# Clock-warming matmuls in the first recurrent layer's loop and the clearing of the PSUM bank that accumulates early attention

A Trainium2 kernel in raw Bass, reviewed for correctness before it was run.

## The reference

~~~python
import numpy as np
import jax
import jax.numpy as jnp
def _softmax(x, axis=-1):
    return jax.nn.softmax(x, axis=axis)
def _gelu(x):
    return jax.nn.gelu(x, approximate=True)
def _silu(x):
    return jax.nn.silu(x)
def _sigmoid(x):
    return jax.nn.sigmoid(x)
def _layernorm(x, axis=-1, eps=1e-05):
    m = jnp.mean(x, axis=axis, keepdims=True)
    v = jnp.var(x, axis=axis, keepdims=True)
    return (x - m) / jnp.sqrt(v + eps)
def _scatter_add(tgt, idx, src, axis=0):
    return tgt.at[idx].add(src)
def _segment_sum(src, seg, n):
    return jax.ops.segment_sum(src, seg, n)
kernel_name = 'mk_adaln_attn_ffn_d1_seqx_r8_466056'
def setup_inputs(seed: int=0):
    np.random.seed(seed)
    _w = jnp.asarray
    def _rec_inputs():
        import jax
        import jax.numpy as jnp
        _rk = jax.random.key(seed)
        x = -0.0003929 + 0.9999 * jax.random.normal(jax.random.fold_in(_rk, 1), (16, 128, 128), jnp.float32)
        _lenS = 128 - jax.random.randint(jax.random.fold_in(_rk, 7), (16,), 0, max(1, 128 // 4) + 1, jnp.int32)
        _lenS2 = 128 - jax.random.randint(jax.random.fold_in(_rk, 8), (16,), 0, max(1, 128 // 4) + 1, jnp.int32)
        cond_1024 = 0.00513981 + 1.0024 * jax.random.normal(jax.random.fold_in(_rk, 11), (16, 128), jnp.float32)
        return (x, cond_1024)
    x, cond_1024 = _rec_inputs()
    def _L0_cond_setup():
        import jax, jax.numpy as jnp
        import numpy as np
        D = 128
        H = 128
        key = jax.random.key(seed)
        k1, k2, k3, k4 = jax.random.split(key, 4)
        x = jax.random.normal(k1, (32, 64, D), dtype=jnp.float32)
        h0 = jax.random.normal(k2, (32, H), dtype=jnp.float32)
        Wx = jax.random.normal(k3, (D, 4 * H), dtype=jnp.float32) / jnp.sqrt(float(D))
        Wh = jax.random.normal(k4, (H, 4 * H), dtype=jnp.float32) / jnp.sqrt(float(H))
        b = jnp.zeros((4 * H,), dtype=jnp.float32)
        return {'x': x, 'h0': h0, 'Wx': Wx, 'Wh': Wh, 'b': b}
    _L0_cond_all = _L0_cond_setup()
    _L0_cond_in = {k: v for k, v in _L0_cond_all.items() if k in ('Wx', 'Wh', 'b')}
    del _L0_cond_all
    def _L0_attn_setup():
        import jax, jax.numpy as jnp
        import numpy as np
        import math
        IN_DIM = 128
        LATENT_DIM = 32
        OUT_DIM = 128
        def _kaiming(key, fan_out, fan_in):
            std = math.sqrt(2.0 / fan_in)
            return jax.random.normal(key, (fan_out, fan_in), dtype=jnp.float32) * std
        key = jax.random.key(seed)
        kx, kt, kp, kg = jax.random.split(key, 4)
        x = jax.random.normal(kx, (8, 512, IN_DIM), dtype=jnp.float32)
        W_theta = _kaiming(kt, LATENT_DIM, IN_DIM)
        W_phi = _kaiming(kp, LATENT_DIM, IN_DIM)
        W_g = _kaiming(kg, OUT_DIM, IN_DIM)
        return {'x': x, 'W_theta': W_theta, 'W_phi': W_phi, 'W_g': W_g}
    _L0_attn_all = _L0_attn_setup()
    _L0_attn_in = {k: v for k, v in _L0_attn_all.items() if k in ('W_theta', 'W_phi', 'W_g')}
    del _L0_attn_all
    def _L0_cond2_setup():
        import jax, jax.numpy as jnp
        import numpy as np
        import math
        N, T, D, H = (64, 64, 128, 128)
        key = jax.random.key(seed)
        k1, k2, k3, k4 = jax.random.split(key, 4)
        x = jax.random.normal(k1, (N, T, D), dtype=jnp.float32)
        h0 = jax.random.normal(k2, (N, H), dtype=jnp.float32)
        Wx = jax.random.normal(k3, (D, 4 * H), dtype=jnp.float32) / math.sqrt(D)
        Wh = jax.random.normal(k4, (H, 4 * H), dtype=jnp.float32) / math.sqrt(H)
        b = jnp.zeros((4 * H,), dtype=jnp.float32)
        return {'x': x, 'h0': h0, 'Wx': Wx, 'Wh': Wh, 'b': b}
    _L0_cond2_all = _L0_cond2_setup()
    _L0_cond2_in = {k: v for k, v in _L0_cond2_all.items() if k in ('Wx', 'Wh', 'b')}
    del _L0_cond2_all
    def _L0_ffn_setup():
        import jax, jax.numpy as jnp
        import numpy as np
        HIDDEN = 128
        INTER = 512
        key = jax.random.key(seed)
        k1, k2, k3, k4, k5 = jax.random.split(key, 5)
        hidden_states = jax.random.normal(k1, (4, 256, HIDDEN), dtype=jnp.float32)
        W1 = jax.random.normal(k2, (HIDDEN, INTER), dtype=jnp.float32) * (1.0 / np.sqrt(HIDDEN))
        b1 = jax.random.normal(k3, (INTER,), dtype=jnp.float32) * 0.02
        W2 = jax.random.normal(k4, (INTER, HIDDEN), dtype=jnp.float32) * (1.0 / np.sqrt(INTER))
        b2 = jax.random.normal(k5, (HIDDEN,), dtype=jnp.float32) * 0.02
        return {'hidden_states': hidden_states, 'W1': W1, 'b1': b1, 'W2': W2, 'b2': b2}
    _L0_ffn_all = _L0_ffn_setup()
    _L0_ffn_in = {k: v for k, v in _L0_ffn_all.items() if k in ('W1', 'b1', 'W2', 'b2')}
    del _L0_ffn_all
    return {'x': x, 'cond_1024': cond_1024, 'L0_cond_Wx': _L0_cond_in['Wx'], 'L0_cond_Wh': _L0_cond_in['Wh'], 'L0_cond_b': _L0_cond_in['b'], 'L0_attn_W_theta': _L0_attn_in['W_theta'], 'L0_attn_W_phi': _L0_attn_in['W_phi'], 'L0_attn_W_g': _L0_attn_in['W_g'], 'L0_cond2_Wx': _L0_cond2_in['Wx'], 'L0_cond2_Wh': _L0_cond2_in['Wh'], 'L0_cond2_b': _L0_cond2_in['b'], 'L0_ffn_W1': _L0_ffn_in['W1'], 'L0_ffn_b1': _L0_ffn_in['b1'], 'L0_ffn_W2': _L0_ffn_in['W2'], 'L0_ffn_b2': _L0_ffn_in['b2']}
def reference(x, cond_1024, L0_cond_Wx, L0_cond_Wh, L0_cond_b, L0_attn_W_theta, L0_attn_W_phi, L0_attn_W_g, L0_cond2_Wx, L0_cond2_Wh, L0_cond2_b, L0_ffn_W1, L0_ffn_b1, L0_ffn_W2, L0_ffn_b2):
    import jax
    import jax.numpy as jnp
    def _L0_cond_ref(x, h0, Wx, Wh, b):
        import jax, jax.numpy as jnp
        import numpy as np
        D = 128
        H = 128
        Hdim = h0.shape[1]
        x_proj = jnp.einsum('ntd,df->ntf', x, Wx) + b
        def step(carry, xp_t):
            prev_h, prev_c = carry
            h_bar = xp_t + prev_h @ Wh
            i = jax.nn.sigmoid(h_bar[:, 0:Hdim])
            f = jax.nn.sigmoid(h_bar[:, Hdim:2 * Hdim])
            o = jax.nn.sigmoid(h_bar[:, 2 * Hdim:3 * Hdim])
            g = jnp.tanh(h_bar[:, 3 * Hdim:4 * Hdim])
            next_c = f * prev_c + i * g
            next_h = o * jnp.tanh(next_c)
            return ((next_h, next_c), next_h)
        c0 = jnp.zeros_like(h0)
        xs = jnp.swapaxes(x_proj, 0, 1)
        _, hs = jax.lax.scan(step, (h0, c0), xs)
        return jnp.swapaxes(hs, 0, 1)
    def _L0_attn_ref(x, W_theta, W_phi, W_g):
        import jax, jax.numpy as jnp
        import numpy as np
        import math
        IN_DIM = 128
        LATENT_DIM = 32
        OUT_DIM = 128
        def _kaiming(key, fan_out, fan_in):
            std = math.sqrt(2.0 / fan_in)
            return jax.random.normal(key, (fan_out, fan_in), dtype=jnp.float32) * std
        theta_x = jnp.einsum('bnf,lf->bnl', x, W_theta)
        phi_x = jnp.einsum('bnf,lf->bnl', x, W_phi)
        fun_g_x = jnp.einsum('bnf,of->bno', x, W_g)
        scale = 1.0 / math.sqrt(IN_DIM)
        att = jnp.einsum('bnl,bml->bnm', theta_x, phi_x) * scale
        return jnp.einsum('bnm,bmo->bno', att, fun_g_x)
    def _L0_cond2_ref(x, h0, Wx, Wh, b):
        import jax, jax.numpy as jnp
        import numpy as np
        import math
        N, T, D, H = (64, 64, 128, 128)
        Hdim = h0.shape[1]
        c0 = jnp.zeros_like(h0)
        xW = jnp.einsum('ntd,dk->tnk', x, Wx) + b
        def step(carry, xw_t):
            prev_h, prev_c = carry
            a = xw_t + prev_h @ Wh
            i = jax.nn.sigmoid(a[:, :Hdim])
            f = jax.nn.sigmoid(a[:, Hdim:2 * Hdim])
            o = jax.nn.sigmoid(a[:, 2 * Hdim:3 * Hdim])
            g = jnp.tanh(a[:, 3 * Hdim:])
            next_c = f * prev_c + i * g
            next_h = o * jnp.tanh(next_c)
            return ((next_h, next_c), next_h)
        _, hs = jax.lax.scan(step, (h0, c0), xW)
        return jnp.transpose(hs, (1, 0, 2))
    def _L0_ffn_ref(hidden_states, W1, b1, W2, b2):
        import jax, jax.numpy as jnp
        import numpy as np
        HIDDEN = 128
        INTER = 512
        h = jax.nn.relu(jnp.einsum('bsh,hi->bsi', hidden_states, W1) + b1)
        return jnp.einsum('bsi,ih->bsh', h, W2) + b2
    x = x + _L0_attn_ref(_L0_cond_ref(x, cond_1024, L0_cond_Wx, L0_cond_Wh, L0_cond_b), L0_attn_W_theta, L0_attn_W_phi, L0_attn_W_g)
    x = x + _L0_ffn_ref(_L0_cond2_ref(x, cond_1024, L0_cond2_Wx, L0_cond2_Wh, L0_cond2_b), L0_ffn_W1, L0_ffn_b1, L0_ffn_W2, L0_ffn_b2)
    return x
_drawn_inputs = setup_inputs
def setup_inputs(seed=0):
    import zlib
    import numpy as np
    out = dict(_drawn_inputs(seed))
    spreads = {'L0_cond_b': (0.0, 0.1), 'L0_cond2_b': (0.0, 0.294)}
    factors = {'L0_ffn_b1': 4.233, 'L0_ffn_b2': 2.885}
    for name, (base, spread) in spreads.items():
        noise = np.random.default_rng([zlib.crc32(name.encode()), seed]).standard_normal(out[name].shape)
        drawn = base * np.exp(spread * noise) if base else spread * noise
        out[name] = jnp.asarray(drawn.astype(out[name].dtype))
    for name, factor in factors.items():
        out[name] = (out[name] * factor).astype(out[name].dtype)
    return out
~~~

## The kernel before

This version failed with a data race:

~~~text
PsumBankConflict: PSUM bank conflict (core 0): Activation READ(bankU) and the earlier PE WRITE(bankU) both use PSUM bank 5, partitions 0-31, and nothing orders them: the earlier instruction is PE instruction #63 and engine Activation is only synchronized with PE instructions through #61. Two engines may not access one 2048-byte PSUM bank within the same 32-partition quadrant at the same time, reads included and whether or not their bytes overlap (here partitions 0-127 on PE and 0-127 on Activation): the bank is one single-ported RAM per partition and the hardware does not arbitrate. On trn2 the NEFF runs to completion and NRT reports TRAINIUM_NC_ERROR_TYPE_PSUM_COLLISION (NRT_EXEC_COMPLETED_WITH_ERR, code 1004), a colliding read can return corrupted data and a colliding Activation or DVE write is mostly dropped; measured for every pairing of a PE write, an Activation read or write and a DVE read or write in one block, clean across quadrants and across banks. Order the two with a semaphore wait, or put them on different banks. (neuron-cc's scheduler fences such pairs, in a pass concourse does not run; Tile serializes the accesses to each PSUM bank.)
Prior Instruction I-331 :  PE Matmult out=[dt.float32@bankU_set:[[512, 128], [1, 512]]] in=[dt.bfloat16@warm_x_set:[[512, 128], [1, 512]], dt.bfloat16@warm_w_set:[[128, 128], [1, 128]]] start_tensor_calc=True stop_tensor_calc=True tile_size=(128, 128) tile_position=(0, 0) 
[cut]
~~~

~~~python
import math
from contextlib import ExitStack
import concourse.bass as bass
from concourse import mybir
def build(nc, x, cond, l1_wx, l1_wh, l1_b, w_theta, w_phi, w_g,
          l2_wx, l2_wh, l2_b, f_w1, f_b1, f_w2, f_b2, out):
    f32 = mybir.dt.float32
    bf16 = mybir.dt.bfloat16
    f16 = mybir.dt.float16
    ALU = mybir.AluOpType
    ACT = mybir.ActivationFunctionType
    NB, T, D = x.shape
    H = D
    LAT = w_theta.shape[0]
    P = 128
    CH = P // NB
    NCH = T // CH
    ITER = NCH // 2
    STEPS = 2 * CH
    NJ = f_w1.shape[1] // P
    WARM1 = [2, 1, 1, 1, 1, 1, 1, 3]
    WARM2 = [1, 1, 1, 2, 1, 1, 2, 2]
    GI, GF, GO, GG = range(4)
    GATES = [GF, GG, GI, GO]
    GINNER = [GG, GI]
    H_UNIT = 2.0 ** 15
    SC_OUT = 1.0 / math.sqrt(D)
    ctx = ExitStack()
    with ctx:
        def sb(name, shape, dt=f32):
            return ctx.enter_context(nc.sbuf_tensor(name, shape, dt))
        def ps(name):
            return ctx.enter_context(nc.psum_tensor(name, [P, 512], f32))
        def sem(name):
            return ctx.enter_context(nc.semaphore(name))
        x_rows = sb("x_rows", [P, 2, D])
        xT = sb("xT", [P, NCH + 1, P])
        x2T = sb("x2T", [P, NCH + 1, P])
        xin = sb("xin", [P, 2, P])
        xres = sb("xres", [P, 2, P])
        ident = sb("ident", [P, P])
        wx = [sb(f"wx{n}", [P, 4 * H]) for n in (1, 2)]
        wh = [sb(f"wh{n}", [P, 4 * H]) for n in (1, 2)]
        bias = [sb(f"bias{n}", [P, 4]) for n in (1, 2)]
        cond_rows = sb("cond_rows", [NB, H])
        h0 = sb("h0", [P, NB])
        wh_parts = [sb(f"wh_parts{n}", [P, 3, 4 * H], bf16) for n in (1, 2)]
        wh_rest = [sb(f"wh_rest{n}", [P, 4 * H]) for n in (1, 2)]
        whf = [sb(f"whf{n}", [P, H]) for n in (1, 2)]
        wtp = sb("wtp", [P, 2, D])
        wg_rows = sb("wg_rows", [P, D])
        proj = sb("proj", [P, 2, D])
        w1 = sb("w1", [P, NJ * P])
        w2 = sb("w2", [P, NJ, D])
        b1 = sb("b1", [P, NJ])
        b2 = sb("b2", [P, D])
        fgate = sb("fgate", [P, NB])
        ogate = sb("ogate", [P, NB])
        scan = sb("scan", [P, 98])
        h_hi = sb("h_hi", [P, STEPS, NB], f16)
        h_lo = sb("h_lo", [P, STEPS, NB], f16)
        warm = sb("warm", [P, 1])
        warm_w = sb("warm_w", [P, P], bf16)
        warm_x = sb("warm_x", [P, 512], bf16)
        zeros = sb("zeros", [P, 2 * P], bf16)
        ring = sb("ring", [P, STEPS, NB])
        hist = sb("hist", [P, NCH, P])
        rows = sb("rows", [P, 2, 2 * D])
        rows_t = sb("rows_t", [P, NB, 2 * D])
        rows0 = sb("rows0", [P, D])
        proj_at = sb("proj_at", [P, D])
        queries = sb("queries", [P, 2 * P])
        batch_of = sb("batch_of", [NB, P])
        same_batch = sb("same_batch", [P, 2 * P])
        scores = sb("scores", [P, 2 * P])
        p_batch = sb("p_batch", [P, NB, D])
        relu = sb("relu", [P, NJ, P])
        y_sb = sb("y_sb", [P, 2, D])
        gibank = [ps("gibank0"), ps("gibank1")]
        fobank = [ps("fobank0"), ps("fobank1")]
        cell = ps("cell")
        bankU, bankV, bankY = ps("bankU"), ps("bankV"), ps("bankY")
        c_scan, tanhc = cell[:, 0:3 * NB], cell[:, 3 * NB:4 * NB]
        c_psum = c_scan.rearrange("p (b k) -> p b k", k=3)[:, :, 2]
        scan_mul, scan_add = scan[:, 0:3 * NB], scan[:, 3 * NB + 1:6 * NB + 1]
        gi_slots = scan[:, 2:6 * NB + 2].rearrange("p (g b k) -> p g b k", g=2, k=3)[:, :, :, 0]
        fc_slots = scan_add.rearrange("p (b k) -> p b k", k=3)[:, :, 2]
        ident_ready = sem("ident_ready")
        weights2_loaded = sem("weights2_loaded")
        cond_loaded = sem("cond_loaded")
        rows_loaded = [sem("rows_loaded0"), sem("rows_loaded1")]
        x_transposed = sem("x_transposed")
        xT_kept = sem("xT_kept")
        cond_transposed = sem("cond_transposed")
        wtp_cleared = sem("wtp_cleared")
        attn_w_loaded = sem("attn_w_loaded")
        proj_ready = sem("proj_ready")
        consts_ready = sem("consts_ready")
        scan_set = sem("scan_set")
        wx_ready = sem("wx_ready")
        wh_ready = sem("wh_ready")
        bias_ready = sem("bias_ready")
        gate_banks_opened = sem("gate_banks_opened")
        seeded = [sem("seeded1"), sem("seeded2")]
        wx1_loaded = sem("wx1_loaded")
        wh1_loaded = sem("wh1_loaded")
        bias1_loaded = sem("bias1_loaded")
        set2_ready = sem("set2_ready")
        h0_kept = sem("h0_kept")
        rows_kept = sem("rows_kept")
        f_ready = [sem("f_ready1"), sem("f_ready2")]
        gi_ready = [sem("gi_ready1"), sem("gi_ready2")]
        o_ready = [sem("o_ready1"), sem("o_ready2")]
        f_done = [sem("f_done1"), sem("f_done2")]
        gi_done = [sem("gi_done1"), sem("gi_done2")]
        tanh_done = [sem("tanh_done1"), sem("tanh_done2")]
        fc_done = [sem("fc_done1"), sem("fc_done2")]
        c_cleared = sem("c_cleared")
        c_ready = [sem("c_ready1"), sem("c_ready2")]
        h_ready = [sem("h_ready1"), sem("h_ready2")]
        hi_ready = [sem("hi_ready1"), sem("hi_ready2")]
        lo_ready = [sem("lo_ready1"), sem("lo_ready2")]
        parts_ready = [sem("parts_ready1"), sem("parts_ready2")]
        hist_done = sem("hist_done")
        rows_ready = sem("rows_ready")
        rows_moved = [sem("rows_moved0"), sem("rows_moved1")]
        outer_ready = sem("outer_ready")
        p_kept = sem("p_kept")
        late_attn_ready = sem("late_attn_ready")
        batch_ready = sem("batch_ready")
        queries_ready = sem("queries_ready")
        queries_kept = sem("queries_kept")
        scores_ready = sem("scores_ready")
        scores_kept = sem("scores_kept")
        rows0_ready = sem("rows0_ready")
        rows0_kept = sem("rows0_kept")
        early_attn_ready = sem("early_attn_ready")
        x2_first = sem("x2_first")
        x2_done = sem("x2_done")
        xin_loaded = [sem("xin_loaded0"), sem("xin_loaded1")]
        xres_loaded = [sem("xres_loaded0"), sem("xres_loaded1")]
        x2_projected = sem("x2_projected")
        hidden_ready = sem("hidden_ready")
        relu_done = sem("relu_done")
        relu_act_done = sem("relu_act_done")
        y_ready = sem("y_ready")
        y_copied = sem("y_copied")
        y_stored = [sem("y_stored0"), sem("y_stored1")]
        block = ctx.enter_context(nc.Block())
        def gate_cols(g):
            return slice(g * H, (g + 1) * H)
        x_ctb = x.rearrange("b (c t) d -> c t b d", t=CH)
        out_tb = out.rearrange("b (c t) d -> c t b d", t=CH)
        def split_wh(eng, e, layer):
            done, w, parts, rest = parts_ready[layer], wh[layer], wh_parts[layer], wh_rest[layer]
            e.tensor_scalar(whf[layer][:], w[:, gate_cols(GF)], 1.0 / H_UNIT, None, ALU.mult).then_inc(done, 1)
            e.tensor_scalar(parts[:, 0, :], w[:], 1.0 / H_UNIT, None, ALU.mult).then_inc(done, 1)
            eng.wait_ge(done, 2)
            if layer == 0:
                e.scalar_tensor_tensor(out=rest[:], in0=w[:], scalar=1.0 / H_UNIT, in1=parts[:, 0, :],
                                       op0=ALU.mult, op1=ALU.subtract).then_inc(done, 1)
            else:
                e.tensor_scalar(rest[:], w[:], 1.0 / H_UNIT, None, ALU.mult).then_inc(done, 1)
                eng.wait_ge(done, 3)
                e.tensor_tensor(out=rest[:], in0=rest[:], in1=parts[:, 0, :], op=ALU.subtract).then_inc(done, 1)
            eng.wait_ge(done, 3 + layer)
            e.tensor_copy(parts[:, 1, :], rest[:]).then_inc(done, 1)
            eng.wait_ge(done, 4 + layer)
            e.tensor_tensor(out=parts[:, 2, :], in0=rest[:], in1=parts[:, 1, :], op=ALU.subtract).then_inc(done, 1)
        def start_h(layer):
            nc.vector.memset(h_hi[:, STEPS - 1, :], 0.0).then_inc(hi_ready[layer], 1)
            nc.vector.memset(h_lo[:, STEPS - 1, :], 0.0).then_inc(lo_ready[layer], 1)
            nc.vector.memset(c_psum, 0.0).then_inc(c_cleared, 1)
            nc.vector.wait_ge(c_cleared, layer + 1)
        def load_bias(eng, layer, b, done):
            eng.dma_start(bias[layer][:, 1:4], b[0:3 * H].rearrange("(g p) -> p g", p=P),
                          allow_slow_non_contiguous=True).then_inc(done, 16)
            eng.dma_start(bias[layer][:, 0:1], b[3 * H:4 * H].unsqueeze(1),
                          allow_slow_non_contiguous=True).then_inc(done, 16)
        @block.sync
        def _(sp):
            sp.dma_start(x_rows[:, 0, :], x_ctb[0]).then_inc(rows_loaded[0], 16)
            load_bias(sp, 0, l1_b, bias1_loaded)
            sp.dma_start(cond_rows[:], cond).then_inc(cond_loaded, 16)
            sp.dma_start(x_rows[:, 1, :], x_ctb[1]).then_inc(rows_loaded[1], 16)
            sp.sem_inc(rows_moved[0], 32)
            sp.sem_inc(rows_moved[1], 16)
            def move_rows(c, slot):
                sp.wait_ge(rows_kept, c + 3)
                sp.dma_start(rows_t[c * CH:(c + 1) * CH, :, :], rows[:, slot, :]).then_inc(rows_moved[slot], 16)
            for c in range(NCH):
                if c < NCH - 1:
                    sp.wait_ge(x_transposed, c + 1)
                    sp.dma_start(x_rows[:, c % 2, :], x_ctb[min(c + 2, NCH - 1)]).then_inc(rows_loaded[c % 2], 16)
                if c >= 1:
                    move_rows(c - 1, c % 2)
            move_rows(NCH - 1, 0)
            sp.sem_inc(y_stored[0], 16)
            sp.sem_inc(y_stored[1], 32)
            for slot in range(2):
                sp.sem_inc(xres_loaded[slot], 16)
                sp.sem_inc(xin_loaded[slot], 16)
            sp.wait_ge(x2_done, NB // 4)
            def bring(i, half):
                c = i * 2 + half
                sp.wait_ge(y_ready, c)
                sp.dma_start(xres[:, half:half + 1, :], x2T[:, bass.ds(c, 1), :]).then_inc(xres_loaded[half], 16)
                sp.wait_ge(x2_projected, c)
                sp.dma_start(xin[:, 1 - half:2 - half, :], x2T[:, bass.ds(c + 1, 1), :]
                             ).then_inc(xin_loaded[1 - half], 16)
            def store(c, slot, count):
                sp.wait_ge(y_copied, count + 1)
                sp.dma_start(out_tb[c], y_sb[:, slot, :]).then_inc(y_stored[slot], 16)
            sp.dma_start(xres[:, 1, :], x2T[:, 1, :]).then_inc(xres_loaded[1], 16)
            store(0, 0, 2)
            with sp.Fori(1, ITER) as i:
                bring(i, 0)
                c1 = sp.snap(i * 2 - 1)
                sp.wait_ge(y_copied, c1 + 3)
                sp.dma_start(out_tb[bass.ds(c1, 1)].rearrange("o t b d -> (o t) b d"), y_sb[:, 1, :]
                             ).then_inc(y_stored[1], 16)
                bring(i, 1)
                c2 = sp.snap(i * 2)
                sp.wait_ge(y_copied, c2 + 3)
                sp.dma_start(out_tb[bass.ds(c2, 1)].rearrange("o t b d -> (o t) b d"), y_sb[:, 0, :]
                             ).then_inc(y_stored[0], 16)
            store(NCH - 1, 1, NCH + 1)
            for slot in range(2):
                sp.wait_ge(y_stored[slot], 16 * (NCH // 2 + 1 + slot))
        SET2 = 1 + 3 + 1
        @block.gpsimd
        def _(pool):
            nc.gpsimd.memset(ident[:], 0.0).then_inc(ident_ready, 1)
            pool.wait_ge(ident_ready, 1)
            nc.gpsimd.affine_select(out=ident[:], in_=ident[:], compare_op=ALU.not_equal, fill=1.0, base=0,
                                    pattern=[[-1, P]], channel_multiplier=1).then_inc(ident_ready, 1)
            nc.gpsimd.memset(wtp[:], 0.0).then_inc(wtp_cleared, 1)
            pool.wait_ge(wtp_cleared, 1)
            pool.dma_start(wtp[0:LAT, 0, :], w_theta).then_inc(attn_w_loaded, 16)
            pool.dma_start(wtp[0:LAT, 1, :], w_phi).then_inc(attn_w_loaded, 16)
            pool.dma_start(wg_rows[:], w_g).then_inc(attn_w_loaded, 16)
            load_bias(pool, 1, l2_b, weights2_loaded)
            pool.dma_start(wx[1][:], l2_wx).then_inc(weights2_loaded, 16)
            pool.dma_start(wh[1][:], l2_wh).then_inc(weights2_loaded, 16)
            pool.dma_start(w1[:], f_w1).then_inc(weights2_loaded, 16)
            pool.dma_start(w2[:], f_w2.rearrange("(j p) d -> p j d", p=P)).then_inc(weights2_loaded, 16)
            pool.dma_start(b1[:], f_b1.rearrange("(j p) -> p j", p=P),
                           allow_slow_non_contiguous=True).then_inc(weights2_loaded, 16)
            pool.dma_start(b2[:], f_b2.unsqueeze(0).broadcast_to([P, D])).then_inc(weights2_loaded, 16)
            nc.gpsimd.memset(x2T[:, NCH, :], 0.0).then_inc(set2_ready, 1)
            pool.wait_ge(weights2_loaded, 128)
            for w in (wx[1][:, gate_cols(GG)], wh[1][:, gate_cols(GG)], bias[1][:, 0:1]):
                nc.gpsimd.tensor_scalar(w, w, 2.0, None, ALU.mult).then_inc(set2_ready, 1)
            nc.gpsimd.tensor_scalar(w1[:], w1[:], 1.0 / H_UNIT, None, ALU.mult).then_inc(set2_ready, 1)
            pool.wait_ge(set2_ready, SET2)
            split_wh(pool, nc.gpsimd, 1)
        OUTER_BANKS = [bankU, bankY]
        UP_BANKS = [bankU, cell, gibank[0], fobank[0]]
        @block.tensor
        def _(pe):
            def gate_out(p, g):
                if g in (GF, GO):
                    c0 = P * (g == GO)
                    return fobank[p][:, c0:c0 + P]
                return gibank[p][:, 0:2 * P].rearrange("p (t g b) -> p t g b", g=2, b=NB)[:, :, GINNER.index(g), :]
            def step_out(p, t, g):
                if g in (GF, GO):
                    c0 = P * (g == GO) + NB * t
                    return fobank[p][:, c0:c0 + NB]
                c0 = (2 * t + GINNER.index(g)) * NB
                return gibank[p][:, c0:c0 + NB]
            def moving(tile, g):
                return tile if g in (GF, GO) else tile.rearrange("p (t b) -> p t b", b=NB)
            def project_gate(layer, p, g, tile):
                return nc.tensor.matmul(gate_out(p, g), wx[layer][:, gate_cols(g)], moving(tile, g),
                                        start=False, stop=False, skip_group_check=True)
            def keep_warm(bank, n):
                for _ in range(n):
                    nc.tensor.matmul(bank[:, :], warm_w[:], warm_x[:], start=True, stop=True)
            def initial(layer):
                for g in GATES:
                    nc.tensor.matmul(step_out(0, 0, g), wh[layer][:, gate_cols(g)], h0[:], start=False, stop=True,
                                     skip_group_check=True)
            def step(layer, s, count, fresh=False):
                p, t = s // CH, s % CH
                def passes(h, gs):
                    for g in gs:
                        for part in range(3):
                            last = nc.tensor.matmul(step_out(p, t, g), wh_parts[layer][:, part, gate_cols(g)],
                                                    h[:, (s - 1) % STEPS, :],
                                                    start=False, stop=True, skip_group_check=True)
                    return last
                if fresh:
                    pe.wait_ge(hi_ready[layer], count)
                    passes(h_hi, [GF]).then_inc(f_ready[layer], 1)
                else:
                    pe.wait_ge(h_ready[layer], count)
                    nc.tensor.matmul(step_out(p, t, GF), whf[layer][:], ring[:, (s - 1) % STEPS, :],
                                     start=False, stop=True, skip_group_check=True).then_inc(f_ready[layer], 1)
                pe.wait_ge(hi_ready[layer], count)
                passes(h_hi, [GG, GI])
                pe.wait_ge(lo_ready[layer], count)
                passes(h_lo, [GG, GI]).then_inc(gi_ready[layer], 1)
                pe.wait_ge(f_done[layer], count)
                passes(h_hi, [GO])
                passes(h_lo, [GO]).then_inc(o_ready[layer], 1)
            first_two = hist[:, 0:2, :].rearrange("p c n -> p (c n)")
            pe.wait_ge(consts_ready, 1)
            for bank in (gibank[0], fobank[0], gibank[1], fobank[1]):
                last = nc.tensor.matmul(bank[:, :], warm_w[:], warm_x[:], start=True, stop=True, skip_group_check=True)
            last.then_inc(gate_banks_opened, 1)
            pe.wait_ge(consts_ready, 2)
            pe.wait_ge(ident_ready, 2)
            pe.wait_ge(rows_loaded[0], 16)
            nc.tensor.transpose(bankU[:, 0:P], x_rows[:, 0, :], ident[:]).then_inc(x_transposed, 1)
            pe.wait_ge(batch_ready, 1)
            nc.tensor.matmul(bankY[:, P:2 * P], batch_of[:], batch_of[:], start=True, stop=True)
            keep_warm(bankV, 1)
            nc.tensor.matmul(bankV[:, 0:2 * P], warm_w[:], zeros[:], start=True, stop=True, skip_group_check=True)
            pe.wait_ge(cond_loaded, 16)
            nc.tensor.transpose(bankY[:, 0:NB], cond_rows[:], ident[0:NB, 0:NB]).then_inc(cond_transposed, 1)
            pe.wait_ge(xT_kept, 1)
            pe.wait_ge(wx_ready, 1)
            pe.wait_ge(seeded[0], 2)
            for g in GATES:
                project_gate(0, 0, g, xT[:, 0, :])
            pe.wait_ge(h0_kept, 1)
            pe.wait_ge(wh_ready, 1)
            initial(0)
            pe.wait_ge(attn_w_loaded, 48)
            nc.tensor.matmul(bankY[:, 0:P], wtp[:, 1, :], wtp[:, 0, :], start=True, stop=True)
            nc.tensor.matmul(bankY[:, 2 * P:3 * P], wtp[:, 0, :], wtp[:, 1, :], start=True, stop=True)
            nc.tensor.transpose(bankY[:, P:2 * P], wg_rows[:], ident[:]).then_inc(proj_ready, 1)
            pe.wait_ge(parts_ready[0], 5)
            def row_products(half, bank):
                nc.tensor.matmul(bank[:, 0:2 * D], ring[:, CH * half:CH * half + CH, :].rearrange("p t b -> p (t b)"),
                                 proj[:].rearrange("p a n -> p (a n)"), start=True, stop=True).then_inc(rows_ready, 1)
            def score_products(c0, keys, q0, n):
                return nc.tensor.matmul(bankY[:, 2 * P + c0:2 * P + c0 + n], keys, queries[:, q0:q0 + n],
                                        start=True, stop=True)
            def early_attention(values, c0, q0, n):
                return nc.tensor.matmul(bankV[:, q0:q0 + n], values, scores[:, c0:c0 + n],
                                        start=False, stop=True, skip_group_check=True)
            with pe.Fori(0, ITER) as i:
                for s in range(STEPS):
                    p, t = s // CH, s % CH
                    step(0, s, i * STEPS + (s + 1))
                    if t == 0:
                        pe.wait_ge(rows_loaded[1 - p], i * 16 + 16 * (p + 1))
                        nc.tensor.transpose(bankU[:, 0:P], x_rows[:, 1 - p, :], ident[:]).then_inc(x_transposed, 1)
                    if t == 1:
                        pe.wait_ge(rows_kept, i * 2 + (p + 1))
                        row_products(1 - p, bankY)
                    if t == 2:
                        pe.wait_ge(xT_kept, i * 2 + (p + 2))
                        nc.tensor.matmul(bankU[:, 0:2 * P], proj_at[:], first_two, start=True, stop=True
                                         ).then_inc(queries_ready, 1)
                    if t in (3, 5):
                        if t == 3:
                            pe.wait_ge(seeded[0], i * 4 + (2 * p + 4))
                        rhs = xT[:, bass.ds(i * 2 + (p + 1), 1), :].rearrange("p c n -> p (c n)")
                        for g in {3: GATES[0:2], 5: GATES[2:4]}[t]:
                            project_gate(0, 1 - p, g, rhs)
                    if t == 4:
                        pe.wait_ge(queries_kept, i * 2 + (p + 1))
                        pe.wait_ge(rows_kept, i * 2 + (p + 2))
                        score_products(0, ring[:, CH * (1 - p):CH * (2 - p), :].rearrange("p t b -> p (t b)"), 0, 2 * P
                                       ).then_inc(scores_ready, 1)
                    if t == 6:
                        pe.wait_ge(scores_kept, i * 2 + (p + 1))
                        early_attention(rows[:, p, D:2 * D], 0, 0, 2 * P)
                    keep_warm(bankU, WARM1[t])
            pe.wait_ge(set2_ready, SET2)
            last_keys = ring[:, CH:STEPS, :].rearrange("p t b -> p (t b)")
            pe.wait_ge(h_ready[0], T + 1)
            score_products(0, last_keys, 0, P).then_inc(scores_ready, 1)
            row_products(1, bankU)
            pe.wait_ge(seeded[1], 2)
            initial(1)
            pe.wait_ge(scores_kept, NCH + 1)
            pe.wait_ge(rows_kept, NCH + 2)
            early_attention(rows[:, 0, D:2 * D], 0, 0, P).then_inc(early_attn_ready, 1)
            pe.wait_ge(x2_first, 1)
            for g in GATES:
                last = project_gate(1, 0, g, x2T[:, 0, :])
            last.then_inc(x2_projected, 1)
            pe.wait_ge(parts_ready[1], 6)
            def outer_pair(q):
                if q >= 2:
                    pe.wait_ge(p_kept, q - 1)
                for k in range(2):
                    last = nc.tensor.matmul(OUTER_BANKS[q % len(OUTER_BANKS)][:, P * k:P * k + P],
                                            rows_t[:, 2 * q + k, 0:D], rows_t[:, 2 * q + k, D:2 * D],
                                            start=True, stop=True)
                last.then_inc(outer_ready, 1)
            hist_b = hist[:, 2:NCH, :].rearrange("p c (t b) -> p b (c t)", b=NB)
            LATE = T - STEPS
            def attend_quad(q):
                pe.wait_ge(p_kept, 2 * q + 2)
                if q >= 2:
                    pe.wait_ge(x2_done, q - 1)
                elif q == 1:
                    pe.wait_ge(p_kept, NB // 2)
                for k in range(4):
                    last = nc.tensor.matmul((bankV, bankY)[q % 2][:, LATE * k:LATE * k + LATE],
                                            p_batch[:, 4 * q + k, :],
                                            hist_b[:, 4 * q + k, :], start=True, stop=True)
                last.then_inc(late_attn_ready, 1)
            def ffn_up(half, j, bank=bankU):
                return nc.tensor.matmul(bank[:, P * j:P * j + P],
                                        w1[:, j * P:j * P + P],
                                        ring[:, CH * half:CH * half + CH, :].rearrange("p t b -> p (t b)"),
                                        start=True, stop=True)
            def ffn_down(j):
                return nc.tensor.matmul(bankY[:, 0:D], relu[:, j, :], w2[:, j, :], start=False, stop=(j == NJ - 1))
            def residual(x2):
                return nc.tensor.matmul(bankY[:, 0:D], x2, ident[:], start=True, stop=False)
            for s in range(STEPS):
                step(1, s, s + 1, fresh=(s == 0))
                if s == 0:
                    nc.tensor.matmul(bankU[:, 0:D], hist[:, 0, :], proj[:, 1, :], start=True, stop=True
                                     ).then_inc(rows0_ready, 1)
                    score_products(0, last_keys, P, P)
                    score_products(P, hist[:, 0, :], P, P).then_inc(scores_ready, 1)
                if s == 2:
                    pe.wait_ge(scores_kept, NCH + 2)
                    pe.wait_ge(rows0_kept, 1)
                    early_attention(rows[:, 0, D:2 * D], 0, P, P)
                    early_attention(rows0[:], P, P, P).then_inc(early_attn_ready, 1)
                    keep_warm(bankU, 1)
                if s == 3:
                    pe.wait_ge(rows_moved[1], 16 * (ITER + 1))
                    pe.wait_ge(rows_moved[0], 16 * (ITER + 2))
                if s in (3, 4, 5, 6):
                    outer_pair(2 * s - 6)
                    outer_pair(2 * s - 5)
                if s == 4:
                    pe.wait_ge(seeded[1], 4)
                    pe.wait_ge(x2_first, 2)
                if s in (4, 5, 6, 7):
                    last = project_gate(1, 1, GATES[s - 4], x2T[:, 1, :])
                if s == 7:
                    last.then_inc(x2_projected, 1)
                if s in (7, 8, 9, 10):
                    attend_quad(s - 7)
                if s == 11:
                    for j in range(NJ):
                        last = ffn_up(0, j)
                    last.then_inc(hidden_ready, 2)
                if s == 12:
                    pe.wait_ge(x2_done, NB // 4)
                    residual(x2T[:, 0, :])
                if s in (13, 14, 15):
                    if s == 13:
                        pe.wait_ge(seeded[1], 6)
                    for g in {13: GATES[0:1], 14: GATES[1:2], 15: GATES[2:4]}[s]:
                        last = project_gate(1, 0, g, x2T[:, 2, :])
                if s == 15:
                    last.then_inc(x2_projected, 1)
                if s == 13:
                    pe.wait_ge(relu_done, 4 + 2)
                    ffn_down(0)
                    ffn_down(1)
                if s == 14:
                    pe.wait_ge(relu_done, 4 + 4)
                    ffn_down(2)
                    ffn_down(3).then_inc(y_ready, 2)
                if s >= 13:
                    keep_warm(bankV, 1 + 2 * (s == 15))
            with pe.Fori(1, ITER) as i:
                for s in range(STEPS):
                    p, t = s // CH, s % CH
                    step(1, s, i * STEPS + (s + 1))
                    c = i * 2 + p
                    if t == 0:
                        for j in range(2):
                            ffn_up(1 - p, j)
                    if t == 1:
                        for j in range(2, 4):
                            last = ffn_up(1 - p, j)
                        last.then_inc(hidden_ready, 1)
                    if t == 2:
                        pe.wait_ge(xres_loaded[1 - p], i * 16 + 16)
                        pe.wait_ge(y_copied, c + 1)
                        residual(xres[:, 1 - p, :])
                    if t == 4:
                        pe.wait_ge(relu_done, c * 4 + 2)
                        ffn_down(0)
                        ffn_down(1)
                    if t == 5:
                        pe.wait_ge(relu_done, c * 4 + 4)
                        ffn_down(2)
                        ffn_down(3).then_inc(y_ready, 1)
                    if t == 2:
                        pe.wait_ge(xin_loaded[1 - p], i * 16 + 16)
                    if t in (2, 3, 6, 7):
                        g = {2: GF, 3: GG, 6: GI, 7: GO}[t]
                        if t == 2:
                            pe.wait_ge(seeded[1], i * 4 + (2 * p + 4))
                        last = project_gate(1, 1 - p, g, xin[:, 1 - p, :])
                    if t == 7:
                        last.then_inc(x2_projected, 1)
                    keep_warm(bankV, WARM2[t])
            pe.wait_ge(xres_loaded[1], 16 * (ITER + 1))
            pe.wait_ge(y_copied, NCH + 1)
            residual(xres[:, 1, :])
            pe.wait_ge(hi_ready[1], T + 1)
            for j in range(NJ):
                ffn_up(1, j, UP_BANKS[j]).then_inc(hidden_ready, 1)
            for j in range(NJ):
                if j % 2 == 0:
                    pe.wait_ge(relu_done, 4 * NCH + 1 + j // 2)
                else:
                    pe.wait_ge(relu_act_done, 1 + j // 2)
                last = ffn_down(j)
            last.then_inc(y_ready, 1)
        @block.scalar
        def _(act):
            act.dma_start(wh[0][:], l1_wh).then_inc(wh1_loaded, 16)
            act.dma_start(wx[0][:], l1_wx).then_inc(wx1_loaded, 16)
            act.wait_ge(ident_ready, 2)
            nc.scalar.activation(warm[:], ident[:, 0:1], ACT.Sigmoid)
            act.wait_ge(x_transposed, 1)
            nc.scalar.copy(xT[:, 0, :], bankU[:, 0:P]).then_inc(xT_kept, 1)
            act.wait_ge(cond_transposed, 1)
            nc.scalar.copy(h0[:], bankY[:, 0:NB])
            nc.scalar.copy(same_batch[:].rearrange("p (c n) -> p c n", c=2),
                           bankY[:, P:2 * P].unsqueeze(1).broadcast_to([P, 2, P])).then_inc(h0_kept, 1)
            act.wait_ge(proj_ready, 1)
            nc.scalar.mul(proj[:, 0, :], bankY[:, 0:P], SC_OUT / H_UNIT ** 2)
            nc.scalar.mul(proj_at[:], bankY[:, 2 * P:3 * P], SC_OUT / H_UNIT ** 2)
            nc.scalar.mul(proj[:, 1, :], bankY[:, P:2 * P], 1.0 / H_UNIT).then_inc(rows_kept, 1)
            def step(layer, s, n):
                p, t = s // CH, s % CH
                n1 = n + 1
                act.wait_ge(f_ready[layer], n1)
                nc.scalar.activation(fgate[:], fobank[p][:, NB * t:NB * t + NB],
                                     ACT.Sigmoid).then_inc(f_done[layer], 1)
                act.wait_ge(gi_ready[layer], n1)
                nc.scalar.activation(gi_slots,
                                     gibank[p][:, 2 * NB * t:2 * NB * (t + 1)].rearrange("p (g b) -> p g b", g=2),
                                     ACT.Tanh, scale=0.5).then_inc(gi_done[layer], 1)
                act.wait_ge(o_ready[layer], n1)
                nc.scalar.activation(ogate[:], fobank[p][:, P + NB * t:P + NB * t + NB],
                                     ACT.Sigmoid).then_inc(tanh_done[layer], 1)
                act.wait_ge(c_ready[layer], n1)
                nc.scalar.activation(tanhc, c_psum, ACT.Tanh,
                                     scale=0.5).then_inc(tanh_done[layer], 1)
            def keep_rows(slot, i, c, bank=bankY):
                act.wait_ge(rows_moved[slot], i * 16 + 16)
                act.wait_ge(rows_ready, c + 1)
                nc.scalar.copy(rows[:, slot, :], bank[:, 0:2 * D]).then_inc(rows_kept, 1)
            with act.Fori(0, ITER) as i:
                for s in range(STEPS):
                    step(0, s, i * STEPS + s)
                    p, t = s // CH, s % CH
                    if t == 1:
                        c = act.snap(i * 2 + (p + 1))
                        act.wait_ge(x_transposed, i * 2 + (p + 2))
                        nc.scalar.copy(xT[:, bass.ds(c, 1), :].rearrange("p c n -> p (c n)"),
                                       bankU[:, 0:P]).then_inc(xT_kept, 1)
                    if t == 2:
                        keep_rows(p, i, i * 2 + p)
                    if t == 3:
                        act.wait_ge(queries_ready, i * 2 + (p + 1))
                        nc.scalar.copy(queries[:], bankU[:, 0:2 * P]).then_inc(queries_kept, 1)
            keep_rows(0, ITER, NCH, bankU)
            for s in range(STEPS):
                step(1, s, s)
                if s == 0:
                    act.wait_ge(rows0_ready, 1)
                    nc.scalar.copy(rows0[:], bankU[:, 0:D]).then_inc(rows0_kept, 1)
                if s in (3, 4, 5, 6):
                    for q in (2 * s - 6, 2 * s - 5):
                        act.wait_ge(outer_ready, q + 1)
                        nc.scalar.copy(p_batch[:, 2 * q:2 * q + 2, :].rearrange("p a n -> p (a n)"),
                                       OUTER_BANKS[q % 2][:, 0:2 * D]).then_inc(p_kept, 1)
            with act.Fori(1, ITER) as i:
                for s in range(STEPS):
                    step(1, s, i * STEPS + s)
            for j in (1, 3):
                act.wait_ge(hidden_ready, NCH + 1 + j)
                nc.scalar.activation(relu[:, j, :], UP_BANKS[j][:, P * j:P * j + P], ACT.Relu,
                                     bias=b1[:, j:j + 1]).then_inc(relu_act_done, 1)
        @block.vector
        def _(dve):
            def seed_gi(layer, p):
                nc.vector.tensor_copy(gibank[p][:, 0:2 * P].rearrange("p (t g b) -> p t g b", g=2, b=NB),
                                      bias[layer][:, 0:2].unsqueeze(1).unsqueeze(3).broadcast_to([P, CH, 2, NB])
                                      ).then_inc(seeded[layer], 1)
            def seed_fo(layer, p):
                nc.vector.tensor_copy(fobank[p][:, 0:2 * P].rearrange("p (g n) -> p g n", g=2),
                                      bias[layer][:, 2:4].unsqueeze(2).broadcast_to([P, 2, P])
                                      ).then_inc(seeded[layer], 1)
            nc.vector.memset(warm_w[:], 1.0)
            nc.vector.memset(warm_x[:], 1.0).then_inc(consts_ready, 1)
            nc.vector.memset(zeros[:], 0.0).then_inc(consts_ready, 1)
            nc.vector.memset(ring[:, CH:STEPS, :], 0.0).then_inc(h_ready[0], 1)
            nc.vector.memset(hist[:, 0:2, :], 0.0)
            dve.wait_ge(ident_ready, 2)
            nc.vector.tensor_copy(batch_of[:].rearrange("p (t b) -> p t b", b=NB),
                                  ident[0:NB, 0:NB].unsqueeze(1).broadcast_to([NB, CH, NB])).then_inc(batch_ready, 1)
            nc.vector.memset(scan[:], 1.0).then_inc(scan_set, 1)
            dve.wait_ge(scan_set, 1)
            nc.vector.memset(scan_mul.rearrange("p (b k) -> p b k", k=3)[:, :, 0], 0.0).then_inc(scan_set, 1)
            start_h(0)
            dve.wait_ge(bias1_loaded, 32)
            nc.vector.tensor_scalar(bias[0][:, 0:1], bias[0][:, 0:1], 2.0, None, ALU.mult).then_inc(bias_ready, 1)
            dve.wait_ge(gate_banks_opened, 1)
            dve.wait_ge(bias_ready, 1)
            seed_gi(0, 0)
            seed_fo(0, 0)
            dve.wait_ge(wh1_loaded, 16)
            nc.vector.tensor_scalar(wh[0][:, gate_cols(GG)], wh[0][:, gate_cols(GG)], 2.0, None,
                                    ALU.mult).then_inc(wh_ready, 1)
            dve.wait_ge(wx1_loaded, 16)
            nc.vector.tensor_scalar(wx[0][:, gate_cols(GG)], wx[0][:, gate_cols(GG)], 2.0, None,
                                    ALU.mult).then_inc(wx_ready, 1)
            dve.wait_ge(wh_ready, 1)
            split_wh(dve, nc.vector, 0)
            def step(layer, s, n):
                n1 = n + 1
                dve.wait_ge(f_done[layer], n1)
                nc.vector.tensor_tensor(out=fc_slots, in0=fgate[:], in1=c_psum,
                                        op=ALU.mult).then_inc(fc_done[layer], 1)
                dve.wait_ge(gi_done[layer], n1)
                dve.wait_ge(fc_done[layer], n1)
                nc.vector.tensor_tensor_scan(out=c_scan, data0=scan_mul, data1=scan_add, initial=0.0,
                                             op0=ALU.mult, op1=ALU.add).then_inc(c_ready[layer], 1)
                dve.wait_ge(tanh_done[layer], n * 2 + 2)
                nc.vector.scalar_tensor_tensor(out=ring[:, s, :], in0=tanhc, scalar=H_UNIT, in1=ogate[:],
                                               op0=ALU.mult, op1=ALU.mult).then_inc(h_ready[layer], 1)
                nc.vector.scalar_tensor_tensor(out=h_hi[:, s, :], in0=tanhc, scalar=H_UNIT, in1=ogate[:],
                                               op0=ALU.mult, op1=ALU.mult).then_inc(hi_ready[layer], 1)
                dve.wait_ge(hi_ready[layer], n + 2)
                nc.vector.tensor_tensor(out=h_lo[:, s, :], in0=ring[:, s, :], in1=h_hi[:, s, :],
                                        op=ALU.subtract).then_inc(lo_ready[layer], 1)
            def keep_scores(n):
                nc.vector.tensor_tensor(out=scores[:, 0:n], in0=bankY[:, 2 * P:2 * P + n], in1=same_batch[:, 0:n],
                                        op=ALU.mult).then_inc(scores_kept, 1)
            def early_x2(c):
                dve.wait_ge(early_attn_ready, c + 1)
                nc.vector.tensor_tensor(out=x2T[:, c, :], in0=bankV[:, P * c:P * c + P], in1=xT[:, c, :],
                                        op=ALU.add).then_inc(x2_first, 1)
            with dve.Fori(0, ITER) as i:
                for s in range(STEPS):
                    step(0, s, i * STEPS + s)
                    p, t = s // CH, s % CH
                    if t == 1:
                        seed_gi(0, 1 - p)
                    if t == 2:
                        seed_fo(0, 1 - p)
                    if t == 5:
                        dve.wait_ge(scores_ready, i * 2 + (p + 1))
                        keep_scores(2 * P)
                    if t == CH - 1:
                        c = dve.snap(i * 2 + p)
                        nc.vector.tensor_copy(hist[:, bass.ds(c, 1), :].rearrange("p c n -> p (c n)"),
                                              ring[:, CH * p:CH * p + CH, :].rearrange("p t b -> p (t b)")
                                              ).then_inc(hist_done, 1)
            dve.wait_ge(set2_ready, SET2)
            seed_gi(1, 0)
            seed_fo(1, 0)
            dve.wait_ge(scores_ready, NCH + 1)
            keep_scores(P)
            dve.wait_ge(lo_ready[0], T + 1)
            start_h(1)
            dve.sem_inc(h_ready[1], 1)
            early_x2(0)
            def late_x2(q):
                dve.wait_ge(late_attn_ready, q + 1)
                nc.vector.tensor_tensor(out=late(x2T)[:, 4 * q:4 * q + 4],
                                        in0=(bankV, bankY)[q % 2][:, 0:4 * (T - STEPS)].rearrange(
                                            "p (b c t) -> p b c t", b=4, t=CH),
                                        in1=late(xT)[:, 4 * q:4 * q + 4], op=ALU.add).then_inc(x2_done, 1)
            def late(tile):
                return tile[:, 2:NCH, :].rearrange("p c (t b) -> p b c t", b=NB)
            dve.sem_inc(y_copied, 2)
            dve.sem_inc(relu_done, 4)
            def relu_block(j, bank=bankU):
                nc.vector.tensor_scalar(relu[:, j, :], bank[:, P * j:P * j + P],
                                        b1[:, j:j + 1], 0.0, ALU.add, ALU.max).then_inc(relu_done, 1)
            for s in range(STEPS):
                step(1, s, s)
                if s == 0:
                    dve.wait_ge(scores_ready, NCH + 2)
                    keep_scores(2 * P)
                if s == 1:
                    seed_gi(1, 1)
                    seed_fo(1, 1)
                if s == 2:
                    early_x2(1)
                if s in (7, 8, 9, 10):
                    late_x2(s - 7)
                if s == 11:
                    seed_gi(1, 0)
                    seed_fo(1, 0)
                if s == 12:
                    dve.wait_ge(hidden_ready, 2)
                    relu_block(0)
                    relu_block(1)
                if s == 13:
                    relu_block(2)
                    relu_block(3)
                if s == 15:
                    dve.wait_ge(y_stored[0], 16)
                    dve.wait_ge(y_ready, 2)
                    nc.vector.tensor_tensor(out=y_sb[:, 0, :], in0=bankY[:, 0:D], in1=b2[:],
                                            op=ALU.add).then_inc(y_copied, 1)
            with dve.Fori(1, ITER) as i:
                for s in range(STEPS):
                    p, t = s // CH, s % CH
                    step(1, s, i * STEPS + s)
                    c = i * 2 + p
                    if t == 0:
                        seed_gi(1, 1 - p)
                    if t == 1:
                        seed_fo(1, 1 - p)
                    if t == 2:
                        dve.wait_ge(hidden_ready, c + 1)
                        relu_block(0)
                        relu_block(1)
                    if t == 3:
                        relu_block(2)
                        relu_block(3)
                    if t == 6:
                        dve.wait_ge(y_stored[1 - p], i * 16 + 16)
                        dve.wait_ge(y_ready, c + 1)
                        nc.vector.tensor_tensor(out=y_sb[:, 1 - p, :], in0=bankY[:, 0:D], in1=b2[:],
                                                op=ALU.add).then_inc(y_copied, 1)
            for j in (0, 2):
                dve.wait_ge(hidden_ready, NCH + 1 + j)
                relu_block(j, UP_BANKS[j])
            dve.wait_ge(y_stored[1], 16 * ITER + 16)
            dve.wait_ge(y_ready, NCH + 1)
            nc.vector.tensor_tensor(out=y_sb[:, 1, :], in0=bankY[:, 0:D], in1=b2[:], op=ALU.add).then_inc(y_copied, 1)
_INS = ['x', 'cond_1024', 'L0_cond_Wx', 'L0_cond_Wh', 'L0_cond_b', 'L0_attn_W_theta', 'L0_attn_W_phi', 'L0_attn_W_g',
        'L0_cond2_Wx', 'L0_cond2_Wh', 'L0_cond2_b', 'L0_ffn_W1', 'L0_ffn_b1', 'L0_ffn_W2', 'L0_ffn_b2']
def kernel(**inputs):
    import numpy as _np
    import concourse.bacc as _bacc
    from concourse import mybir as _mybir
    from concourse.bass_utils import run_bass_kernel_spmd as _run
    nc = _bacc.Bacc("TRN2", target_bir_lowering=False, num_devices=1)
    arrays, args = {}, []
    for name in _INS:
        a = _np.ascontiguousarray(inputs[name])
        arrays[f"in_{name}_dram"] = a
        args.append(nc.dram_tensor(f"in_{name}_dram", a.shape, _mybir.dt.from_np(a.dtype), kind="ExternalInput").ap())
    x = inputs['x']
    out = nc.dram_tensor("out_0_dram", tuple(x.shape), _mybir.dt.float32, kind="ExternalOutput").ap()
    build(nc, *args, out)
    r = _run(nc, [arrays], core_ids=[0])
    return r.results[0]["out_0_dram"]
~~~

## The change

The kernel runs two LSTM layers with linear attention and an FFN overlapped into their steps, and fills idle TensorE time with dummy matmuls so that the array clock stays high. In the first layer's loop the dummy matmuls now add a zero product into bankV, which only TensorE touches there, instead of overwriting bankU, which ScalarE reads. The opening matmul on bankV now clears all 512 columns, so the zero additions land on defined data and leave the running early-attention sums intact.

~~~diff
--- before.py
+++ after.py
@@ -273,8 +273,11 @@
                 return tile if g in (GF, GO) else tile.rearrange("p (t b) -> p t b", b=NB)
             def project_gate(layer, p, g, tile):
                 return nc.tensor.matmul(gate_out(p, g), wx[layer][:, gate_cols(g)], moving(tile, g),
                                         start=False, stop=False, skip_group_check=True)
+            def add_zeros(bank, n):
+                for _ in range(n):
+                    nc.tensor.matmul(bank[:, :], zeros[:, 0:P], warm_x[:], start=False, stop=True, skip_group_check=True)
             def keep_warm(bank, n):
                 for _ in range(n):
                     nc.tensor.matmul(bank[:, :], warm_w[:], warm_x[:], start=True, stop=True)
             def initial(layer):
@@ -315,9 +318,9 @@
             nc.tensor.transpose(bankU[:, 0:P], x_rows[:, 0, :], ident[:]).then_inc(x_transposed, 1)
             pe.wait_ge(batch_ready, 1)
             nc.tensor.matmul(bankY[:, P:2 * P], batch_of[:], batch_of[:], start=True, stop=True)
             keep_warm(bankV, 1)
-            nc.tensor.matmul(bankV[:, 0:2 * P], warm_w[:], zeros[:], start=True, stop=True, skip_group_check=True)
+            nc.tensor.matmul(bankV[:, :], zeros[:, 0:P], warm_x[:], start=True, stop=True, skip_group_check=True)
             pe.wait_ge(cond_loaded, 16)
             nc.tensor.transpose(bankY[:, 0:NB], cond_rows[:], ident[0:NB, 0:NB]).then_inc(cond_transposed, 1)
             pe.wait_ge(xT_kept, 1)
             pe.wait_ge(wx_ready, 1)
@@ -368,9 +371,9 @@
                                        ).then_inc(scores_ready, 1)
                     if t == 6:
                         pe.wait_ge(scores_kept, i * 2 + (p + 1))
                         early_attention(rows[:, p, D:2 * D], 0, 0, 2 * P)
-                    keep_warm(bankU, WARM1[t])
+                    add_zeros(bankV, WARM1[t])
             pe.wait_ge(set2_ready, SET2)
             last_keys = ring[:, CH:STEPS, :].rearrange("p t b -> p (t b)")
             pe.wait_ge(h_ready[0], T + 1)
             score_products(0, last_keys, 0, P).then_inc(scores_ready, 1)
~~~

## The check

The check is the build for the chip, then a run in the instruction-level simulator with its race detector on. The run must end, and the outputs must be finite and agree with the reference within bounds. The ways it can end:

A. it passes
B. a data race: two accesses to the same memory (SBUF, PSUM or DRAM) that nothing orders, a PSUM bank conflict among them
C. a semaphore race: a wait that different increments can meet, or an increment or clear that is not ordered with a wait and can change what the wait sees
D. deadlock or hang: instructions wait on each other for ever, whether the build finds the cycle, the simulator stops, or the run times out
E. NaN or inf turns up in an output or on the way
F. wrong values: finite, but they differ from the reference by more than the check allows
G. a read of memory that was never written or still holds another tile's data, or an access out of bounds
H. the build refuses the kernel: no space, an operand or instruction that the hardware rules do not allow, or a check of the builder such as low-precision accumulation
I. the chip stops the program with an error

## The review, before the run

**bankU, the earlier collision.** In the first loop bankU now has two PE writes per chunk.
- The `t == 0` transpose is read by ScalarE at `t == 1`. The next PE write, the query product at `t == 2`, waits `xT_kept >= i*2+p+2`. The count is 1 from setup plus one per chunk, so it matches.
- The query product is read by ScalarE at `t == 3`. PE waits `queries_kept >= i*2+p+1` at `t == 4`, before the next chunk's transpose.
- After the loop, `row_products(1, bankU)` is released by `rows_kept >= NCH+2 = 18` (1+16+1).
- In layer two, `rows0_kept` precedes `keep_warm(bankU, 1)`. The outer pairs are paced by `p_kept`, and the `ffn_up` blocks by `relu_done`.

**bankV, the new target.** Inside the loop only PE touches it, through `early_attention` and `add_zeros`, in program order. The first outside reader is `early_x2(0)`, which waits `early_attn_ready >= 1`. That increment sits on a matmul issued after the last `add_zeros`. PE then waits `x2_first >= 1`, and `x2_first >= 2` before `attend_quad(0)`. The `keep_warm(bankV, ...)` calls start at `s >= 13`, after `x2_done >= 4`.

**Written bits and values.** The Trainium skill's PSUM page says a matmul without the first flag adds where the bit is set. The opening matmul is `bankV[:, :], zeros[:, 0:P], warm_x[:]` with `start=True`: 128×128 by 128×512, filling one bank with 0 and setting every column's bit. The old form cleared only 256 columns; `add_zeros` covers 512, so the widening is needed and present. Zero times 1.0 adds exact zero. `zeros` and `warm_x` are covered by `consts_ready >= 2`. No `start=True` hits bankV again until early attention is drained.

**bankY.** Row products at `t == 1` wait for the previous `rows_kept`. Scores at `t == 4` wait `rows_kept >= 2i+p+2`. `scores_kept` at `t == 6` frees the bank for the next chunk.

**Gate banks and cell.**
- PE writes the output gate only after `f_done`.
- Seeds go to the other parity and are counted 4i+2p+4.
- The extra projection into bank 0 in the last chunk is overwritten by `seed_gi(1, 0)` and `seed_fo(1, 0)`, which follow it through step 15's `f_done`.
- ScalarE and VectorE alternate on `cell` through `c_ready` and `tanh_done`.

**Early attention coverage.** `hist[:, 0:2]` starts at zero.
- Query chunk 0 meets key chunks 0–14 in the loop and 15 after it.
- Query chunk 1 meets 1–14 in the loop, then 15 and 0 at layer-two steps 0 and 2.
- PE does not wait on `hist_done`, but the next `h_ready` comes from a later VectorE instruction, so the order holds.

**DMA counts.**
- `rows_loaded[0]` reaches 144, as the last trip requires.
- `rows_moved[0]` is 144 before the final `keep_rows` and 160 at the PE wait; `rows_moved[1]` reaches 144.
- `xres_loaded[1]` ends at 144, and `y_stored` at 144 and 160. `y_copied` ends at 18.
- `hidden_ready` is 16 before the tail, then 17–20. `relu_done` is 64, then 65 and 66.
- Reuse of each DMA slot follows a consumer's wait, so no two transfers in flight on one semaphore can satisfy the same wait.

**Deadlock.** `add_zeros` has no wait or increment. SP's chain of `x_transposed`, `rows_kept` and `y_copied` always depends on earlier PE work.

**Numerics and reads.** Scaled h stays at or below 32768, inside fp16. Spare chunk 16 of `xT` is written by the duplicate load, and that of `x2T` by the Pool memset.

**Least trust.** Everything past the first chunk: the previous run stopped at its first bankU read, so it gives no evidence about early attention across trips or the handover to layer two. The counts above close there.

Chances: A 86%, B 5%, C 1%, D 2%, E 1%, F 3%, G 1%, H 1%, I 0%.
Forecast: A.

## The result

The version passed the check. It also gave the right result on a Trainium2 chip.

## Why

**What the earlier run decides.** Counting PE matmuls from the start, set-up issues 20:
- four bank openings, one x transpose, one `batch_of` product, one `keep_warm`, one bankV opening and one cond transpose
- four projections, four initial products and three weight products

A first-layer step issues 1+6+6+6 = 19, so step 0 ends at 39. The transpose is 40, the two `keep_warm` matmuls of `t == 0` are 41 and 42, step 1 is 43 to 61, the row product is 62 and the `keep_warm(bankU, WARM1[1])` is 63.

The last PE increment that ScalarE waits for in `step(0, 1, ...)` is `o_ready`, on matmul 61, which gives "only synchronized with PE instructions through #61". It then reads bankU for the xT copy while 63 may be writing it. Those lines also had a value fault, not run to its end: 41 and 42 overwrite all 512 columns, transpose included, before ScalarE copies it.

**bankU now.** In the first loop only the transpose and the query product write it. The query product waits `pe.wait_ge(xT_kept, i * 2 + (p + 2))`, where set-up gives one and each chunk one. The next transpose comes after `pe.wait_ge(queries_kept, i * 2 + (p + 1))` at `t == 4`. No unguarded write stands between either producer and its copy.

**bankV as the new target.** Through the whole loop only PE touches it, and matmuls on one engine write in issue order, so no semaphore is needed there. The first outside read is `early_x2(0)`, behind `dve.wait_ge(early_attn_ready, c + 1)`. That increment is on a matmul issued after the last `add_zeros`. PE then waits `x2_first` at 1 before going on, and at 2 before the late products reuse the bank.

**The sums.** `WARM1` adds to 11, so 16 chunks put 176 dummy matmuls over the running attention sums. They keep the numbers right for two reasons in one line: the stationary operand is `zeros[:, 0:P]`, and `start=False` adds instead of overwriting. `warm_x` holds finite ones, so each product is exactly zero.

- With `start=True` each dummy would replace the sum by zero.
- With `warm_w` kept as weights, each dummy would add 128 to every element.
- On bankY the dummies would meet ScalarE and VectorE reads.

**The wider opening matmul.** `nc.tensor.matmul(bankV[:, :], zeros[:, 0:P], warm_x[:], start=True` writes zero and sets the bit in all 512 columns. The older 256-column form was also zero. By the Trainium skill's PSUM page it would have cleared the bits of the whole bank, so the first `add_zeros` would have overwritten columns 256 to 511 with zero. Nothing reads columns 256 to 447 before `attend_quad` rewrites them, and nothing reads columns 448 to 511 at all. The wider form is clearer, but these rules do not show it to be necessary.

**What is not settled.** The new lines with the old opening matmul were not run. No timing is shown, so nothing says whether zero products keep the array clock up as well as the earlier ones.

## On a chip

This version also gave the right result on the chip, so correctness rests on that run. Whether the zero-valued dummy matmuls do their job of keeping the array clock high is left open by a correctness check, and nothing shown measures it.

## The review in hindsight

The forecast was right. The step that decided it was "Inside the loop only PE touches it", joined to the check that `early_attn_ready` sits on a matmul after the last `add_zeros`, and to the zero operand with `start=False`.

Two statements were looser than the code.

"so the widening is needed and present" does not follow. The old opening cleared the bits of the whole bank, so the first `add_zeros` would have written zero into columns 256 to 511, and nobody reads them before they are rewritten.

"the previous run stopped at its first bankU read" is also wrong. The first such read is the set-up copy into `xT[:, 0, :]`. Counting matmuls to 63 puts the stop at the copy of `t == 1` in the first trip.

The review also passed over the overwritten transpose in the old lines, which shows that moving the dummies cured more than a collision.

## What to carry to other kernels

When filler matmuls are added, list every engine that touches their bank between two fillers. Here a bank that only TensorE touched, with full-array matmuls, needed no new wait; where another engine reads or writes the bank, each filler must be ordered against that access. If the bank holds a running sum, the filler must not carry the first flag, and on the sum's own columns it must add an exact zero; here an opening matmul with the flag came before both. Check also that an overwriting filler does not land on a producer's columns before they are copied, since that destroys data even when a wait removes the collision.
